# A change to a kernel

A Trainium2 kernel in raw Bass. Each change is traced through the code before it is run; then its result is given, and at the end why.

## The inputs

From the reference program:

~~~python
kernel_name = 'mk_perceiver_d2_seqx_r8_a295b5'
~~~

The reference program's inputs, by name, type and shape:

~~~text
x: float32 [16, 64, 512]
ctx_4096: float32 [16, 1601, 512]
L0_xattn_Wq: float32 [512, 512]
L0_xattn_Wk: float32 [512, 128]
L0_xattn_Wv: float32 [512, 128]
L0_xattn_Wo: float32 [512, 512]
L0_attn_A_log: float32 [512, 16]
L0_attn_D: float32 [512]
L0_attn_x_proj_w: float32 [48, 512]
L0_attn_dt_proj_w: float32 [512, 16]
L0_attn_dt_proj_b: float32 [512]
L0_ffn_w_gate: float32 [256, 512]
L0_ffn_s_wgate: float32 [256]
L0_ffn_w_up: float32 [256, 512]
L0_ffn_s_wup: float32 [256]
L0_ffn_w_down: float32 [512, 256]
L0_ffn_s_wdown: float32 [512]
L0_ffn_inv_gate: float32 [512]
L0_ffn_inv_up: float32 [512]
L0_ffn_inv_inter: float32 [256]
L1_xattn_Wq: float32 [1536, 512]
L1_xattn_Wk: float32 [384, 512]
L1_xattn_Wv: float32 [384, 512]
L1_xattn_Wo: float32 [512, 1536]
L1_attn_W_in: float32 [2048, 512]
L1_attn_conv_w: float32 [1024, 4]
L1_attn_conv_b: float32 [1024]
L1_attn_Wx: float32 [64, 1024]
L1_attn_dt_ln_w: float32 [32]
L1_attn_b_ln_w: float32 [16]
L1_attn_c_ln_w: float32 [16]
L1_attn_Wdt: float32 [1024, 32]
L1_attn_dt_bias: float32 [1024]
L1_attn_A: float32 [1024, 16]
L1_attn_D_param: float32 [1024]
L1_attn_W_out: float32 [512, 1024]
L1_ffn_W_base: float32 [512, 512]
L1_ffn_b_base: float32 [512]
L1_ffn_W_gate: float32 [8, 512]
L1_ffn_W_thr: float32 [512]
L1_ffn_b_thr: float32 [1]
L1_ffn_A_w: float32 [8, 16, 512]
L1_ffn_B_w: float32 [8, 512, 16]
~~~

## The kernel

This version passes the check below. Parts that the changes do not touch are left out, as marked.

~~~python
from contextlib import ExitStack
import concourse.bass as bass
from concourse import mybir
F32 = mybir.dt.float32
BF16 = mybir.dt.bfloat16
F32R = mybir.dt.float32r
ALU = mybir.AluOpType
ACT = mybir.ActivationFunctionType
AX_X = mybir.AxisListType.X
P = 128
B, S, D = 16, 64, 512
CTX = 1601
# ... lines 13 to 100 left out
class TileNorm:
# ... lines 102 to 136 left out
    def normalise(self, dve, t):
        dve.wait_ge(self.rstd_ready, t + 1)
        if t >= 2:
            dve.wait_ge(self.t_full, t - 1)
        self.nc.vector.tensor_scalar(self.xn[:, t % 2, :], self.X[:, t, :], self.mv[:, t, 0:1], self.rstd[:, t:t + 1],
                                     ALU.subtract, ALU.mult).then_inc(self.xn_ready, 1)
# ... lines 143 to 157 left out
        self.B = r.sb("Bn", [P, NR, HALF])
# ... lines 159 to 380 left out
def project_out(nc, consts, tag, X, XnT, o_scratch, rec_scratch, Wo, heads, hd):
    G = 4
    QT = 256
    with ExitStack() as stack:
# ... lines 385 to 398 left out
        with nc.Block() as block:
# ... lines 400 to 421 left out
            def _(dve):
# ... lines 423 to 427 left out
                for t in range(NPAIR):
# ... lines 429 to 435 left out
                    if t >= 3:
                        norm.normalise(dve, t - 3)
                for t in range(NPAIR - 2, NPAIR):
                    add(t)
                    norm.normalise(dve, t - 1)
                norm.normalise(dve, NPAIR - 1)
# ... lines 442 to 472 left out
def l0_attention(nc, consts, X, x_rows, ctx_in, Wq, Wk, Wv, k_scratch, q_scratch, o_scratch, den_scratch):
# ... lines 474 to 481 left out
    NC = len(CH)
    CTXP = CTX + 1
    NU = 4 * NC
    NX = NU + 1
# ... lines 486 to 491 left out
    def maxima(k):
        return range(min(NU, NU * k // 10), min(NU, NU * (k + 1) // 10))
    def projection(j, g, k):
        for c in range(NC if j + 1 < B else 0):
# ... lines 496 to 500 left out
            elif k // 3 == c:
# ... lines 502 to 506 left out
    with ExitStack() as stack:
# ... lines 508 to 524 left out
        e_full, e_free = r.sem("e_full"), r.sem("e_free")
        x_full, x_free = r.sem("x_full"), r.sem("x_free")
# ... lines 527 to 556 left out
        def step_body(first):
# ... lines 558 to 565 left out
            def nth_x(b, g, u):
                return u if first else NX * (2 * b + g - 1) + u
# ... lines 568 to 611 left out
            def drain(act, key):
# ... lines 613 to 620 left out
                elif kind == "V":
# ... lines 622 to 627 left out
            def read_maxima(dve, link, b, g, between=None):
                for u in range(NU):
# ... lines 630 to 633 left out
                    nc.vector.tensor_reduce(mxc[:, u % 4, :, u // 4], psX[:, x % 2, :, 0:w], axis=AX_X, op=ALU.max
                                            ).then_inc(x_free, 1)
                dve.wait_ge(x_free, nth_x(b, g, NU))
# ... lines 637 to 640 left out
                x = nth_x(b, g, NU)
# ... lines 642 to 646 left out
                ins.then_inc(x_free, 1)
            def maximum(pe, b, g, u):
# ... lines 649 to 651 left out
                if x >= 2:
                    pe.wait_ge(x_free, x - 1)
# ... lines 654 to 665 left out
            def max_rows(pe, b, g):
                x = nth_x(b, g, NU)
                pe.wait_ge(x_free, x - 1)
                pe.wait_ge(mp_ready, x // NX + 1)
# ... lines 670 to 704 left out
            def first_batch():
                with nc.Block() as block:
# ... lines 707 to 770 left out
                    def _(dve):
# ... lines 772 to 783 left out
                        for t in range(NPAIR):
                            norm.normalise(dve, t)
# ... lines 786 to 795 left out
                    def _(pe):
# ... lines 797 to 833 left out
                        for u in range(4 * (NC - 2), NU):
# ... lines 835 to 837 left out
            def all_batches():
                N = STEPS * B
                with nc.Block() as block:
# ... lines 841 to 887 left out
                    def _(act):
# ... lines 889 to 894 left out
                        for n in range(N):
# ... lines 896 to 905 left out
                            nc.scalar.activation(probs[0:KW[k], n % NPR, :, :].rearrange("p h q -> p (h q)"),
                                                 psE[0:KW[k], :], ACT.Exp, scale=HD ** -0.5).then_inc(e_free, 1)
# ... lines 908 to 922 left out
                    def _(pe):
                        def scores(n):
                            s, k = divmod(n, KT)
                            j, g = divmod(s, 2)
                            if n >= 1:
                                pe.wait_ge(e_free, n)
                            if k == 0 and s:
                                pe.wait_ge(x_free, nth_x(j, g, NU) + 1)
                            for pair in range(2):
                                for o in range(2):
                                    rows = slice(64 * o, 64 * o + ROWS)
                                    col = 512 * o + HQ * pair
                                    last = nc.tensor.matmul(psE[0:KW[k], col:col + HQ],
                                                            Kst[j % 2][rows, 2 * g + pair, P * k:P * k + KW[k]],
                                                            Qst[j % 2][rows, 2 * g + pair, :], start=True, stop=True)
                            last.then_inc(e_full, 1)
                        def weigh(n):
                            s, k = divmod(n, KT)
                            j, g = divmod(s, 2)
                            pe.wait_ge(e_free, n + 1)
                            if k == 0 and s:
                                pe.wait_ge(o_copied, s)
                            for c, (t0, nt) in enumerate(TILES):
                                if g == 0 and k == t0 and j:
                                    pe.wait_ge(y_free, nth_y(("T", j, c)) + 1)
                            for h in range(HG):
                                last = nc.tensor.matmul(psO[32 * h:32 * h + HD + 1, 0:HQ],
                                                        V[j % 2][0:KW[k], k, HG * g + h, :],
                                                        probs[0:KW[k], n % NPR, 2 * (h % 2) + h // 2, :],
                                                        start=(k == 0), stop=(k == KT - 1), skip_group_check=True,
                                                        tile_position=(0, 32 * h))
                            last.then_inc(probs_used, 1)
                        pe.wait_ge(sums_cleared, 1)
                        for n in range(N):
                            s, k = divmod(n, KT)
                            to = divmod(s + 1, 2)
                            units = maxima(k) if to[0] < B else ()
                            for u in units[:1]:
                                maximum(pe, *to, u)
                            scores(n)
                            for u in units[1:]:
                                maximum(pe, *to, u)
                            if n:
                                weigh(n - 1)
# ... lines 967 to 971 left out
                        weigh(N - 1)
# ... lines 973 to 1019 left out
def l0_mamba(nc, consts, X, A_log, Dw, xproj, dtw, dtb, bc_scratch, ffn_weights, project):
    R, CN = 16, D // P
    RN = R + 2 * N_STATE
    with ExitStack() as stack:
# ... lines 1024 to 1026 left out
        wdt = r.sb("wdt", [R, D])
# ... lines 1028 to 1048 left out
        with ExitStack() as inner:
# ... lines 1050 to 1053 left out
            with nc.Block() as block:
                @block.sync
                def _(sp):
                    sp.wait_ge(x_out, 2)
                    sp.dma_start(bc_scratch[:, :], xpT[R:RN, :]).then_inc(out_done, 16)
# ... lines 1059 to 1063 left out
                def _(pe):
# ... lines 1065 to 1071 left out
                    for k, c in enumerate(ORDER):
                        if k == CN - 1:
                            pe.wait_ge(b_out, 1)
                        for half in range(2):
                            last = nc.tensor.matmul(ps[:, 2 * c + half, :], wdt[:, bass.ts(c, P)],
                                                    xpT[0:R, bass.ts(half, 512)], start=True, stop=True)
# ... lines 1078 to 1140 left out
        scan_states(nc, consts, "BS", delta, du, duT, lambda t, n: Bt[:, t, R + n:R + n + 1], A, rows, 0, CN, XnT, lambda c: Dd[:, c:c + 1], yT)
# ... lines 1142 to 1184 left out
        link = Chain(pool, self.chain)
# ... lines 1186 to 1192 left out
def l0_ffn(nc, consts, X, W):
    I, IC = W.I, W.IC
    LIMIT = 10.0
    T = NPAIR
    with ExitStack() as stack:
# ... lines 1198 to 1221 left out
        with nc.Block() as block:
            @block.vector
            def _(dve):
# ... lines 1225 to 1229 left out
                def normalise(t):
                    dve.wait_ge(rstd_ready, t + 1)
                    if t >= 2:
                        dve.wait_ge(xg_ready, t - 1)
                        dve.wait_ge(xu_ready, t - 1)
                    nc.vector.tensor_scalar(xb[:, t % 2, :], X[:, t, :], mv[:, t, 0:1], rstd[:, t:t + 1],
                                            ALU.subtract, ALU.mult).then_inc(xb_ready, 1)
                    dve.wait_ge(xb_ready, t + 1)
                    if t == 0:
                        dve.wait_ge(W.loaded, 48)
                    if t >= 3:
                        dve.wait_ge(t_full, 2 * (t - 2))
                    nc.vector.tensor_tensor(xs[:, t % 3, 1, :], xb[:, t % 2, :], W.inv[1], ALU.mult
                                            ).then_inc(xu_ready, 1)
# ... lines 1244 to 1279 left out
                for k in range(-2, T + 3):
# ... lines 1281 to 1290 left out
                    if 0 <= k + 1 < T:
                        normalise(k + 1)
# ... lines 1293 to 1393 left out
                pe.wait_ge(W.split, 3)
                for k in range(1, T + 4):
                    if k - 1 < T:
                        transposes(k - 1)
                    if 0 <= k - 3 < T:
                        down(k - 3)
                    if k - 1 < T:
                        gate_and_up(k - 1)
                    if 0 <= k - 2 < T:
                        inner_transposes(k - 2)
        r.restart()
def l1_attention(nc, consts, X, ctx_in, Wq, Wk, Wv, Wo, q_scratch, o_scratch, x_scratch, xn_scratch):
    H, G, HD, T = 4, 4, 96, 3
    M = T * G
    SL = CTX + S
    NK = 14
    KWD = [119] * 13 + [118]
    K0 = [119 * k for k in range(NK)]
    KR = KWD[0]
    NQ = G * S
    NU = NK // 2
    TILES = [(0, 4), (4, 4), (8, 4), (12, 2)]
    CH = [(K0[k0], sum(KWD[k0:k0 + n])) for k0, n in TILES]
    NC = len(CH)
    NX = 2 * NC
    NKEY = T * NC
    NPR = 3
    QS = 6
    ident, identr = consts["ident"], consts["identr"]
    PASSES = [(c, a, a2) for c in range(DC) for a, a2 in ((0, 0), (0, 1), (1, 0))]
    def even(w):
        return w + w % 2
    def keys_of(j, c):
        return [("K", j, c, t) for t in range(T)]
    def values_of(j, *ks):
        return [("V", j, k) for k in ks]
    Y = []
    for c in range(NC):
        Y += keys_of(0, c)
    Y += values_of(0, *range(11)) + [("R", 0)] + values_of(0, 11)
    for j in range(B):
# ... lines 1435 to 1443 stand in the diff
    nth_v = {key: n for n, key in enumerate(key for key in Y if key[0] == "V")}
    with ExitStack() as stack:
        r = Region(nc, stack, "D")
        flat = X[:, :, :].rearrange("p t d -> p (t d)")
        qs = flat[:, 0:512 * QS].rearrange("p (n t) -> p n t", n=QS)
        Qraw = flat[:, 512 * QS:512 * QS + T * NQ].rearrange("p (m t) -> p m t", m=M)
        def over(name, shape):
            return nc.alloc_sbuf_tensor_at(f"D_{name}", shape, F32, offset=(nc.sbuf_base + 31) // 32 * 32)
        wk_parts = [r.sb(f"wk_{n}", [P, DC, H * HD], F32R) for n in ("hi", "lo")]
        wv_parts = [r.sb(f"wv_{n}", [P, DC, H * HD], F32R) for n in ("hi", "lo")]
        ctx_hi, ctx_lo, ctx_raw, wo, pairs = [], [], [], [], []
        for c, (k0, w) in enumerate(CH):
            if c < NC - 1:
                wo.append(over(f"wo{c}", [P, T, D]))
            ctx_hi.append(r.sb(f"ctx_hi{c}", [P, DC, even(w)], F32R))
            ctx_raw.append(over(f"ctx_raw{c}", [P, DC, even(w)]))
            if c == 0:
                wo_last = over("wo_last", [P, T, D])
            elif c < NC - 1:
                pairs.append(over(f"pair{c}", [P, M, P]))
            ctx_lo.append(r.sb(f"ctx_lo{c}", [P, DC, even(w)], F32R))
        wo.append(wo_last)
        K_parts = [r.sb(f"K_{n}", [P, T, even(SL)], F32R) for n in ("hi", "lo")]
        V = r.sb("V", [P, NK, H, HD])
        Q_parts = [[r.sb(f"Q_{n}{b}", [P, T, NQ], F32R) for n in ("hi", "lo")] for b in range(2)]
        MR = r.sb("MR", [P, NQ], F32R)
        mpz = r.sb("mpz", [P, 2, P], F32R)
        k_ones = r.sb("k_ones", [P, KR], F32R)
        ones = r.sb("ones", [P, 32])
        mxc = r.sb("mxc", [P, 2 * H, NC])
        nm = r.sb("nm", [P, 2 * H])
        recip = r.sb("recip", [P, NQ])
        pch, dch, made = r.sem("pool_chain"), r.sem("dve_chain"), r.sem("made")
        landed = [r.sem(f"landed{c}") for c in range(NC)]
        hi_done = [r.sem(f"hi_done{c}") for c in range(NC)]
        lo_done = [r.sem(f"lo_done{c}") for c in range(NC)]
        q_in, q_split = r.sem("q_in"), r.sem("q_split")
        y_full, k_done, v_done, mr_ready = r.sem("y_full"), r.sem("k_done"), r.sem("v_done"), r.sem("mr_ready")
        p_done = r.sem("p_done")
        e_full, e_free, x_full, x_free = r.sem("e_full"), r.sem("e_free"), r.sem("x_full"), r.sem("x_free")
        mp_ready, w_done, summed, den_done = r.sem("mp_ready"), r.sem("w_done"), r.sem("summed"), r.sem("den_done")
# ... lines 1485 to 1515 left out
        def split_queries(pool, link, j):
            pool.wait_ge(q_in, 16 * (j + 1))
            if j >= 2:
                pool.wait_ge(e_full, NU * (j - 1))
# ... lines 1520 to 1523 left out
        def value_out(act, j, k):
            act.wait_ge(y_full, nth_y[("V", j, k)] + 1)
            if j:
                act.wait_ge(w_done, NU * (j - 1) + k // 2 + 1)
            elif k == 0:
                act.wait_ge(xn_out, 16)
            nc.scalar.activation(V[0:KWD[k], k, :, :].rearrange("p h d -> p (h d)"),
                                 psY[0:KWD[k], nth_y[("V", j, k)] % 2, 0:H * HD], ACT.Copy).then_inc(v_done, 1)
        def keys_out(dve, link, j, c, t):
            n = nth_y[("K", j, c, t)]
            k0, w = CH[c]
            dve.wait_ge(y_full, n + 1)
            if j and t == 0:
                dve.wait_ge(e_full, NU * (j - 1) + min(2 * c + 2, NU))
            hi, lo = (part[:, t, k0:k0 + w] for part in K_parts)
            link(nc.vector.tensor_copy(hi, psY[:, n % 2, 0:w]))
            nc.vector.tensor_tensor(lo, psY[:, n % 2, 0:w], hi.bitcast(F32), ALU.subtract).then_inc(k_done, 1)
        def read_maxima(dve, j, u):
            c, a = divmod(u, 2)
            dve.wait_ge(x_full, NX * j + u + 1)
            nc.vector.tensor_reduce(mxc[:, H * a:H * a + H, c], psE[:, :, 0:CH[c][1]], axis=AX_X, op=ALU.max
                                    ).then_inc(x_free, 1)
        def minus_maxima(dve, link, j):
            dve.wait_ge(x_free, NX * (j + 1))
            link(nc.vector.tensor_reduce(nm[:, :], mxc[:, :, :], axis=AX_X, op=ALU.max, negate=True))
            part = [mpz[:, :, n:P:32] for n in range(2)]
            src = nm[:, :].rearrange("p (a h) -> p a h", a=2)
            link(nc.vector.tensor_copy(part[0], src))
            nc.vector.tensor_tensor(part[1], src, part[0].bitcast(F32), ALU.subtract).then_inc(mp_ready, 1)
        def rows_out(dve, j):
            n = nth_y[("R", j)]
            dve.wait_ge(y_full, n + 1)
            if j:
                dve.wait_ge(e_full, NU * j)
            nc.vector.tensor_copy(MR[:, :], psY[:, n % 2, 0:NQ]).then_inc(mr_ready, 1)
        def place(pe, key):
            n = nth_y[key]
            if n >= 2:
                kind, *which = Y[n - 2]
                if kind == "K":
                    j, c, t = which
                    pe.wait_ge(k_done, NKEY * j + T * c + t + 1)
                elif kind == "V":
                    pe.wait_ge(v_done, nth_v[Y[n - 2]] + 1)
                elif kind == "R":
                    pe.wait_ge(mr_ready, which[0] + 1)
                else:
                    pe.wait_ge(p_done, which[0] + 1)
            return psY[:, n % 2, :]
        def keys(pe, j, c, t):
            to = place(pe, ("K", j, c, t))
            if t == 0:
                pe.wait_ge(lo_done[c], j + 1)
            w = even(CH[c][1])
            parts = (ctx_hi[c], ctx_lo[c])
            for n, (d, a, a2) in enumerate(PASSES):
                last = nc.tensor.matmul(to[:, 0:w], wk_parts[a][:, d, bass.ts(t, P)], parts[a2][:, d, 0:w],
                                        start=(n == 0), stop=(n == len(PASSES) - 1))
            last.then_inc(y_full, 1)
        def values(pe, j, k):
            to = place(pe, ("V", j, k))
            c = chunk_of(k)
            at = slice(K0[k] - CH[c][0], K0[k] - CH[c][0] + KWD[k])
            parts = (ctx_hi[c], ctx_lo[c])
            for n, (d, a, a2) in enumerate(PASSES):
                last = nc.tensor.matmul(to[0:KWD[k], 0:H * HD], parts[a][:, d, at], wv_parts[a2][:, d, :],
                                        start=(n == 0), stop=(n == len(PASSES) - 1))
# ... lines 1591 to 1598 stand in the diff
                pe.wait_ge(q_split, j + 1)
            if a == 0:
                pe.wait_ge(k_done, NKEY * j + T * (c + 1))
            k0, w = CH[c]
            for t in range(T):
                for h in range(H):
                    rows = slice(32 * h, 32 * h + 32)
                    last = nc.tensor.matmul(psE[:, h, 0:even(w)], Q_parts[j % 2][0][rows, t, bass.ts(a, P)],
                                            K_parts[0][rows, t, k0:k0 + even(w)], start=(t == 0), stop=(t == T - 1))
            last.then_inc(x_full, 1)
        def rows_of_maxima(pe, j):
            to = place(pe, ("R", j))
            pe.wait_ge(mp_ready, j + 1)
            for a in range(2):
                last = nc.tensor.matmul(to[:, bass.ts(a, P)], mpz[:, a, :], identr[:, :], start=True, stop=True)
            last.then_inc(y_full, 1)
        with ExitStack() as inner:
            q = Region(nc, inner, "D0")
            wraw = q.sb("wraw", [P, 2, DC, H * HD])
            wq_in, w_split = q.sem("wq_in"), q.sem("w_split")
            x_out, q_full = q.sem("x_out"), q.sem("q_full")
            q_out = [q.sem(f"q_out{n}") for n in range(QS)]
            staged = [q.sem(f"staged{p}") for p in range(2)]
            XnT = V[:, :, :, :].rearrange("p k h d -> p (k h d)")[:, 0:DC * TOK].rearrange("p (c t) -> p c t", c=DC)
            w_in = [q.sem(f"w_in{n}") for n in range(2)]
            wv_hi = q.sem("wv_hi")
            nc.sync.dma_start(wraw[:, 0], Wk).then_inc(w_in[0], 16)
            load_ctx(nc.sync, 0, 0)
            nc.sync.dma_start(wraw[:, 1], Wv).then_inc(w_in[1], 16)
            for c in range(1, NC):
                load_ctx(nc.sync, 0, c)
            wq = q.sb("wq", [P, DC, M * P])
            psE = q.ps("psE", [P, H, 512])
            psY = q.ps("psY", [P, 2, 512])
            norm = TileNorm(nc, q, consts, X, XnT, lambda t: psE[:, t % H, :],
                            V[:, :, :, :].rearrange("p k h d -> p (k h d)")[:, DC * TOK:DC * TOK + 2 * D]
                            .rearrange("p (n d) -> p n d", n=2))
            N = 2 * M
            with nc.Block() as block:
                @block.sync
                def _(sp):
# ... lines 1640 to 1676 left out
                def _(act):
# ... lines 1678 to 1691 left out
                    for k in range(11):
                        value_out(act, 0, k)
                    high_part(act, 1, 0)
                    value_out(act, 0, 11)
                @block.vector
                def _(dve):
# ... lines 1698 to 1705 left out
                    for t in range(NPAIR):
                        norm.normalise(dve, t)
                    for c in range(NC):
                        for t in range(T):
                            keys_out(dve, link, 0, c, t)
# ... lines 1711 to 1720 left out
                    for u in range(NX):
# ... lines 1722 to 1725 left out
                def _(pe):
# ... lines 1727 to 1731 left out
                    for c in range(NC):
                        for t in range(T):
                            if c == NC - 1:
                                pe.wait_ge(made, 1)
                            keys(pe, 0, c, t)
# ... lines 1737 to 1749 left out
                    values(pe, 0, 0)
                    for u in range(NX):
                        maxima(pe, 0, u)
                        values(pe, 0, u + 1)
                    values(pe, 0, 9)
                    values(pe, 0, 10)
                    rows_of_maxima(pe, 0)
                    values(pe, 0, 11)
# ... lines 1758 to 1771 left out
        with nc.Block() as block:
# ... lines 1773 to 1795 left out
                sp.wait_ge(y_full, nth_y[("V", B - 1, 3)] + 1)
                load_wo(0)
                load_wo(3)
                sp.wait_ge(y_full, nth_y[("V", B - 1, 7)] + 1)
                load_wo(1)
                load_pair(0)
                sp.wait_ge(y_full, nth_y[("V", B - 1, 11)] + 1)
                load_wo(2)
                load_pair(1)
                sp.wait_ge(q_split, B)
                sp.dma_start(X[:, :, :], x_scratch).then_inc(x_in, 16)
                for u in range(2, NPAIR - 1):
                    load_pair(u)
                sp.wait_ge(o_out, 16 * (NPAIR - 1))
            @block.gpsimd
            def _(pool):
                link = Chain(pool, pch)
                link.n = 1
                for j in range(B - 1):
                    split_queries(pool, link, j + 1)
                    for c in range(1, NC):
                        low_part(pool, j + 1, c)
                    if j + 2 < B:
                        low_part(pool, j + 2, 0)
            @block.scalar
            def _(act):
                def exponentials(j, n):
                    N = NU * j + n
                    if N >= NPR:
                        act.wait_ge(w_done, N - NPR + 1)
                        act.wait_ge(summed, N - NPR + 1)
                    act.wait_ge(e_full, N + 1)
                    nc.scalar.activation(probs[0:KR, N % NPR, :, :].rearrange("p h q -> p (h q)"),
                                         psE[0:KR, :, :].rearrange("p h q -> p (h q)"), ACT.Exp, scale=HD ** -0.5
                                         ).then_inc(e_free, 1)
                for j in range(B):
                    nxt = j + 1
                    exponentials(j, 0)
                    value_out(act, j, 12)
                    value_out(act, j, 13)
                    for n in range(1, 4):
                        exponentials(j, n)
                        if nxt < B:
                            high_part(act, nxt, n)
                    if nxt < B:
                        value_out(act, nxt, 0)
                    exponentials(j, 4)
                    exponentials(j, 5)
                    if nxt < B:
                        value_out(act, nxt, 1)
                    exponentials(j, 6)
                    if nxt < B:
                        for k in range(2, 11):
                            value_out(act, nxt, k)
                        if nxt + 1 < B:
                            high_part(act, nxt + 1, 0)
                        value_out(act, nxt, 11)
            @block.vector
            def _(dve):
                link = Chain(dve, dch)
                link.n = 1 + NKEY + 2
                def add_up(j, n):
                    N = NU * j + n
                    tile = [probs[:, N % NPR, :, bass.ts(i, NQ)] for i in range(2)]
                    dve.wait_ge(e_free, N + 1)
                    rows = [KWD[2 * n + i] for i in range(2)]
                    if n == 0:
                        if j:
                            dve.wait_ge(den_done, j)
                        nc.vector.tensor_tensor(acc[0:KR, :, :], tile[0][0:KR], tile[1][0:KR], ALU.add
                                                ).then_inc(summed, 1)
                        return
                    dve.wait_ge(summed, N)
                    link(nc.vector.tensor_tensor(acc[0:KR, :, :], acc[0:KR, :, :], tile[0][0:KR], ALU.add))
                    nc.vector.tensor_tensor(acc[0:rows[1], :, :], acc[0:rows[1], :, :], tile[1][0:rows[1]], ALU.add
                                            ).then_inc(summed, 1)
                def normalise(j):
                    dve.wait_ge(den_done, j + 1)
                    link(nc.vector.reciprocal(recip[:, :], psO[:, T, :]))
                    if j >= 2:
                        dve.wait_ge(o_out, 16 * (j // 2))
                    nc.vector.tensor_tensor(OT[:, :, j % 2, :].rearrange("p (t g) q -> p t g q", t=T),
                                            psO[:, 0:T, :].rearrange("p t (g q) -> p t g q", g=G),
                                            recip[:, :].rearrange("p (g q) -> p g q", g=G).unsqueeze(1)
                                            .broadcast_to([P, T, G, S]), ALU.mult).then_inc(normed, 1)
                def residual(u):
                    n = nth_y[("P", u)]
                    dve.wait_ge(y_full, n + 1)
# ... lines 1884 to 1905 stand in the diff
                    keys_out(dve, link, nxt, 3, 0)
                    keys_out(dve, link, nxt, 3, 1)
                    read_maxima(dve, nxt, 5)
                    keys_out(dve, link, nxt, 3, 2)
                    read_maxima(dve, nxt, 6)
                    read_maxima(dve, nxt, 7)
                    minus_maxima(dve, link, nxt)
                    rows_out(dve, nxt)
                for n in range(4):
                    add_up(B - 1, n)
                dve.wait_ge(x_in, 16)
                for n in range(4, 7):
                    residual(n - 4)
                    add_up(B - 1, n)
                residual(3)
                normalise(B - 1)
                for u in range(4, NPAIR):
                    residual(u)
            @block.tensor
            def _(pe):
                def scores(j, n):
                    N = NU * j + n
# ... lines 1928 to 1935 stand in the diff
                    for i in range(2):
                        k = 2 * n + i
                        for t in range(T):
                            for lhs, rhs in ((K_parts[0], hi), (K_parts[0], lo), (K_parts[1], hi)):
                                for h in range(H):
                                    rows = slice(32 * h, 32 * h + 32)
                                    nc.tensor.matmul(psE[0:KR, h, bass.ts(i, NQ)], lhs[rows, t, K0[k]:K0[k] + KR],
                                                     rhs[rows, t, :], start=(t == 0 and lhs is K_parts[0] and rhs is hi),
                                                     stop=False)
                        for h in range(H):
                            rows = slice(32 * h, 32 * h + 32)
                            last = nc.tensor.matmul(psE[0:KR, h, bass.ts(i, NQ)], k_ones[rows, 0:KR], MR[rows, :],
                                                    start=False, stop=True)
                    last.then_inc(e_full, 1)
                def weigh(j, n):
                    N = NU * j + n
                    pe.wait_ge(e_free, N + 1)
                    pe.wait_ge(v_done, nth_v[("V", j, 2 * n + 1)] + 1)
                    if n == 0 and j:
                        pe.wait_ge(normed, j)
                    for i in range(2):
                        k = 2 * n + i
                        for t in range(T):
                            for h in range(H):
                                last = nc.tensor.matmul(psO[32 * h:32 * h + 32, t, :],
                                                        V[0:KWD[k], k, h, bass.ts(t, 32)],
                                                        probs[0:KWD[k], N % NPR, h, bass.ts(i, NQ)],
                                                        start=(k == 0 and t % 2 == 0), stop=(k == NK - 1),
                                                        skip_group_check=True, tile_position=(0, 32 * h))
                    last.then_inc(w_done, 1)
                def denominators(j):
                    pe.wait_ge(summed, NU * (j + 1))
                    for h in range(H):
                        last = nc.tensor.matmul(psO[32 * h:32 * h + 32, T, :], ones[0:KR, :], acc[0:KR, h, :],
                                                start=False, stop=True, skip_group_check=True,
                                                tile_position=(0, 32 * h))
                    last.then_inc(den_done, 1)
                def project(u):
                    to = place(pe, ("P", u))
                    if u == 0:
                        for n in range(NC):
                            pe.wait_ge(wo_in[n], 16)
                    if u < NPAIR - 1:
                        pe.wait_ge(pair_in[u % 2], 16 * (u // 2 + 1))
                    else:
                        pe.wait_ge(normed, B)
                    pair = pair_tile(u)
                    for n in range(M):
                        last = nc.tensor.matmul(to, pair[:, n, :], wo[n // T][:, n % T, :], start=(n == 0), stop=(n == M - 1))
                    last.then_inc(y_full, 1)
                for j in range(B - 1):
                    nxt = j + 1
# ... lines 1988 to 2034 stand in the diff
                values(pe, j, 13)
                for n in range(1, 4):
                    scores(j, n)
                    weigh(j, n - 1)
                project(0)
                for n in range(4, 7):
                    scores(j, n)
                    weigh(j, n - 1)
                    project(n - 3)
                weigh(j, 6)
                denominators(j)
                for u in range(4, NPAIR):
                    project(u)
        r.restart()
def l1_mamba(nc, consts, X, a, bc_scratch):
    DI, R, KC = 1024, 32, 4
    C = DI // P
    RN = R + 2 * N_STATE
    RMS_EPS = 1e-6
    PADDED = S + KC - 1
    CG = 4
    with ExitStack() as stack:
        r = Region(nc, stack, "E")
        U = r.sb("U", [P, C, TOK])
        Gt = r.sb("Gt", [P, C, TOK])
        PT_AT = 225248
        PT = nc.alloc_sbuf_tensor_at("E_PT", [P, TOK], F32, offset=PT_AT)
        PS = r.sb("PS", [P, TOK], F32R)
        A = r.sb("A", [P, C, N_STATE])
        cols = r.sb("cols", [P, C, KC + 3])
        ws = r.sb("ws", [P, DI], F32R)
        duT = r.sb("duT", [P, NPAIR, len(B_ON_PE) * P])
        pr = r.sb("pr", [P, NPAIR, RN])
        Dcol, dtb, cb = KC + 2, KC + 1, KC
        with ExitStack() as inner:
            q = Region(nc, inner, "E1")
            NW = 2
            Xhi, Xlo = q.sb("Xhi", [P, DC, TOK], F32R), q.sb("Xlo", [P, DC, TOK], F32R)
            raw = q.sb("raw", [P, DC, 2, C, P])
            whi, wlo = q.sb("whi", [P, NW, DC, 2, P], F32R), q.sb("wlo", [P, NW, DC, 2, P], F32R)
            up = q.sb("up", [P, 2, B, PADDED])
# ... lines 2076 to 2082 left out
            COPIES = (0, RN, RN + R)
# ... lines 2084 to 2086 left out
            GROUPS = ((0, R), (R, R + N_STATE), (R + N_STATE, RN))
# ... lines 2088 to 2100 left out
            for row in COPIES[1:]:
                nc.sync.dma_start(wx[:, :, row:row + R], a["L1_attn_Wx"][:, :, 0:R]).then_inc(wx_in, 16)
                nc.sync.dma_start(lnw[row:row + R, :], a["L1_attn_dt_ln_w"].rearrange("o n -> n o")).then_inc(wx_in, 16)
            for (lo, hi), name in zip(GROUPS, ("dt", "b", "c")):
                nc.sync.dma_start(lnw[lo:hi, :], a[f"L1_attn_{name}_ln_w"].rearrange("o n -> n o")).then_inc(wx_in, 16)
            for row in COPIES:
                nc.sync.dma_start(wdt[row:row + R, :], a["L1_attn_Wdt"]).then_inc(wdt_in, 16)
# ... lines 2108 to 2116 left out
            with nc.Block() as block:
# ... lines 2118 to 2224 left out
                def _(pool):
# ... lines 2226 to 2232 left out
                    nc.gpsimd.memset(wdt[R:RN, :], 0.0).then_inc(wdt_zero, 1)
# ... lines 2234 to 2239 left out
                    link(nc.gpsimd.memset(share[0:R, :], 0.0))
                    for row in COPIES:
                        link(nc.gpsimd.memset(share[0:R, row:row + R], 1.0 / R))
                    link(nc.gpsimd.memset(share[R:RN, :], 0.0))
                    link(nc.gpsimd.memset(share[R:RN, R:RN], 1.0 / N_STATE))
                    link(nc.gpsimd.affine_select(out=share[R:RN, R:R + N_STATE], in_=share[R:RN, R:R + N_STATE],
                                                 compare_op=ALU.is_ge, fill=0.0, base=N_STATE - 1,
                                                 pattern=[[0, N_STATE]], channel_multiplier=-1))
                    nc.gpsimd.affine_select(out=share[R:RN, R + N_STATE:RN], in_=share[R:RN, R + N_STATE:RN],
# ... lines 2249 to 2252 left out
                    link(nc.gpsimd.tensor_tensor(ws[RN:RN + R, :], wdt[RN:RN + R, :], ws[RN:RN + R, :].bitcast(F32),
# ... lines 2254 to 2260 left out
                def _(dve):
# ... lines 2262 to 2266 left out
                    for half in range(2):
                        first = 4 * half
                        norm.statistics_of(dve, range(first, first + 4))
                        norm.normalise(dve, first)
                        norm.normalise(dve, first + 1)
                        for t in (first, first + 1):
                            norm.normalise(dve, t + 2)
# ... lines 2274 to 2300 left out
                    for half in range(2):
                        dve.wait_ge(ps_hi, half + 1)
                        rest = slice(RN + R, P)
# ... lines 2304 to 2307 left out
        nc.sync.dma_start(bc_scratch[:, :], PT[R:RN, :]).then_inc(out_done, 16)
# ... lines 2309 to 2312 left out
        for g in range(C // CG):
            with ExitStack() as inner:
# ... lines 2315 to 2401 left out
                scan_states(nc, consts, f"ES{g}", delta, du, duT, lambda t, n: pr[:, t, R + n:R + n + 1], A[:, chunk, :], rows, 2 * N_STATE * g, CG, U[:, chunk, :],
                            lambda c: cols[:, CG * g + c, Dcol:Dcol + 1], U[:, chunk, :], Gt[:, chunk, :])
        def project(XnT):
            with ExitStack() as inner:
# ... lines 2406 to 2409 left out
                with nc.Block() as block:
                    @block.vector
                    def _(dve):
                        for t in range(NPAIR):
# ... lines 2414 to 2417 left out
                            if t:
                                norm.normalise(dve, t - 1)
                        norm.normalise(dve, NPAIR - 1)
# ... lines 2421 to 2445 left out
def l1_ffn(nc, consts, X, a, project):
    E, R = 8, 16
    SCALING, MAX_THRESHOLD = 2.0, 0.125
    SM = E * R + E + 1
    with ExitStack() as stack:
# ... lines 2451 to 2454 left out
        bw = r.sb("bw", [E * R, D])
# ... lines 2456 to 2464 left out
        T = NPAIR
# ... lines 2466 to 2469 left out
        hw = r.sb("hw", [P, T, E * R])
# ... lines 2471 to 2478 left out
        with nc.Block() as block:
# ... lines 2480 to 2513 left out
            def _(dve):
# ... lines 2515 to 2517 left out
                g = smalls[:, :, E * R:E * R + E]
# ... lines 2519 to 2541 left out
                for t in range(T):
                    nc.vector.tensor_tensor(hw[:, t, :].rearrange("p (e r) -> p e r", e=E),
                                            small(t)[:, 0:E * R].rearrange("p (e r) -> p e r", e=E),
                                            lg[:, t, 0:E].unsqueeze(2).broadcast_to([P, E, R]),
# ... lines 2546 to 2660 left out
~~~

## The check

Each version is built for the chip and then run in the instruction-level simulator with its race detector on. The run must end, and the outputs must be finite and agree with the reference within bounds. A version can fail by a data race, a semaphore race, a deadlock, NaN or inf, wrong values, a read of memory that it has not written, or a refusal by the build. The simulator fills memory that was never written with NaN and refuses most reads of bytes that still belong to an earlier tile. The race detector takes semaphore waits and drains, with what follows from them, as order. Queue order serves between TensorE's matmuls and transposes, except in the row-tile case below; on another engine it does not order a compute instruction's write after an earlier compute instruction's read, whatever the distance. It also counts as data races, when nothing orders them, two engines on one PSUM bank and 32-partition quadrant, reads included; two matmuls from different row tiles of one tiling mode into one bank and quadrant; and two Pool instructions in which different Q7 cores both read or both write the same 16 partitions, the cores being counted from each operand's start partition. A wait on an engine's compute instruction covers its earlier compute instructions. Most reads of SBUF or PSUM bytes last written under another tensor's name are refused, padding included.

## Change 1, to the kernel above

~~~diff
--- before.py
+++ after.py
@@ -1435,9 +1435,8 @@
         Y += values_of(j, 12, 13)
         n = j + 1
         if n < B:
-            Y += keys_of(n, 0) + values_of(n, 0) + keys_of(n, 1)[:2] + values_of(n, 1) + keys_of(n, 1)[2:]
-            Y += values_of(n, 2) + keys_of(n, 2) + values_of(n, 3) + keys_of(n, 3) + values_of(n, *range(4, 9))
-            Y += [("R", n)] + values_of(n, 9, 10, 11)
+            Y += keys_of(n, 0) + keys_of(n, 1) + values_of(n, 0) + keys_of(n, 2)[:1] + values_of(n, 1)
+            Y += keys_of(n, 2)[1:] + keys_of(n, 3) + values_of(n, *range(2, 10)) + [("R", n)] + values_of(n, 10, 11)
         else:
             Y += [("P", u) for u in range(NPAIR)]
     nth_y = {key: n for n, key in enumerate(Y)}
@@ -1591,8 +1590,8 @@
             last.then_inc(y_full, 1)
         def maxima(pe, j, u):
             c, a = divmod(u, 2)
-            if j and u in (0, 2):
-                pe.wait_ge(e_free, NU * (j - 1) + (4 if u == 0 else NU))
+            if j and u == 0:
+                pe.wait_ge(e_free, NU * j)
             elif u:
                 pe.wait_ge(x_free, NX * j + u)
             if u == 0:
@@ -1884,22 +1883,19 @@
                     nc.vector.tensor_tensor(X[:, u, :], psY[:, n % 2, :], X[:, u, :], ALU.add).then_inc(p_done, 1)
                 for j in range(B - 1):
                     nxt = j + 1
-                    add_up(j, 0)
-                    for n in range(1, 4):
+                    for n in range(NU):
                         add_up(j, n)
-                        keys_out(dve, link, nxt, 0, n - 1)
+                    for t in range(T):
+                        keys_out(dve, link, nxt, 0, t)
                     read_maxima(dve, nxt, 0)
+                    normalise(j)
+                    keys_out(dve, link, nxt, 1, 0)
+                    keys_out(dve, link, nxt, 1, 1)
                     read_maxima(dve, nxt, 1)
-                    keys_out(dve, link, nxt, 1, 0)
-                    add_up(j, 4)
-                    keys_out(dve, link, nxt, 1, 1)
-                    add_up(j, 5)
-                    add_up(j, 6)
                     keys_out(dve, link, nxt, 1, 2)
                     read_maxima(dve, nxt, 2)
                     keys_out(dve, link, nxt, 2, 0)
                     read_maxima(dve, nxt, 3)
-                    normalise(j)
                     keys_out(dve, link, nxt, 2, 1)
                     keys_out(dve, link, nxt, 2, 2)
                     read_maxima(dve, nxt, 4)
@@ -1928,8 +1924,6 @@
                     if n == 0:
                         pe.wait_ge(mr_ready, j + 1)
                         pe.wait_ge(x_free, NX * (j + 1))
-                    elif n == 4 and j + 1 < B:
-                        pe.wait_ge(x_free, NX * (j + 1) + 2)
                     else:
                         pe.wait_ge(e_free, N)
                     hi, lo = Q_parts[j % 2]
@@ -1988,47 +1982,41 @@
                     scores(j, 0)
                     values(pe, j, 12)
                     values(pe, j, 13)
-                    for n in range(1, 4):
+                    for n in range(1, NU):
                         scores(j, n)
                         weigh(j, n - 1)
-                        keys(pe, nxt, 0, n - 1)
-                    weigh(j, 3)
+                    for t in range(T):
+                        keys(pe, nxt, 0, t)
+                    weigh(j, NU - 1)
+                    denominators(j)
                     maxima(pe, nxt, 0)
+                    keys(pe, nxt, 1, 0)
+                    keys(pe, nxt, 1, 1)
+                    maxima(pe, nxt, 1)
+                    keys(pe, nxt, 1, 2)
                     values(pe, nxt, 0)
-                    maxima(pe, nxt, 1)
-                    keys(pe, nxt, 1, 0)
-                    scores(j, 4)
-                    keys(pe, nxt, 1, 1)
-                    scores(j, 5)
-                    weigh(j, 4)
+                    maxima(pe, nxt, 2)
+                    keys(pe, nxt, 2, 0)
                     values(pe, nxt, 1)
-                    scores(j, 6)
-                    weigh(j, 5)
-                    keys(pe, nxt, 1, 2)
-                    weigh(j, 6)
-                    maxima(pe, nxt, 2)
-                    values(pe, nxt, 2)
-                    keys(pe, nxt, 2, 0)
                     maxima(pe, nxt, 3)
-                    denominators(j)
                     keys(pe, nxt, 2, 1)
                     keys(pe, nxt, 2, 2)
-                    values(pe, nxt, 3)
                     maxima(pe, nxt, 4)
                     keys(pe, nxt, 3, 0)
                     keys(pe, nxt, 3, 1)
                     maxima(pe, nxt, 5)
                     keys(pe, nxt, 3, 2)
-                    values(pe, nxt, 4)
+                    for k in range(2, 5):
+                        values(pe, nxt, k)
                     maxima(pe, nxt, 6)
-                    values(pe, nxt, 5)
-                    values(pe, nxt, 6)
+                    for k in range(5, 8):
+                        values(pe, nxt, k)
                     maxima(pe, nxt, 7)
-                    values(pe, nxt, 7)
                     values(pe, nxt, 8)
+                    values(pe, nxt, 9)
                     rows_of_maxima(pe, nxt)
-                    for k in range(9, 12):
-                        values(pe, nxt, k)
+                    values(pe, nxt, 10)
+                    values(pe, nxt, 11)
                 j = B - 1
                 scores(j, 0)
                 values(pe, j, 12)
~~~

### Trace

1. The hunks in order.
 - `Y`: reorders the key, value and row entries of batch n. This changes `nth_y`, so the psY slot `n % 2` and the y_full targets for batches 1 and up.
 - `maxima`: for j > 0, u = 0 now waits e_free for NU * j. The special wait at u = 2 becomes the x_free wait.
 - DVE loop: all seven `add_up(j, n)` run first, then keys_out and read_maxima, with `normalise(j)` after read_maxima 0.
 - `scores`: the branch for n == 4, which waited on x_free, is gone. Every n > 0 waits e_free for N.
 - PE loop: scores 1 to 6 run in one loop, then the three chunk 0 keys of nxt, `weigh(j, NU - 1)`, denominators, and maxima, the other keys and values in a new order.
 No tile, bank or semaphore is added. No hunk touches the second `@block.scalar` body.

2. Does the new Y follow the PE's order? Y for n gives K0 (3), K1 (3), V0, K2[0], V1, K2[1], K2[2], K3 (3), V2 to V9, R, V10, V11. The PE issues keys 0 (3), keys 1,0 and 1,1, keys 1,2, values 0, keys 2,0, values 1, keys 2,1 and 2,2, keys 3 (3), values 2 to 4, 5 to 7, 8, 9, rows, 10, 11. The two sequences are equal, so y_full counts identify the right unit.

3. Positions for batches 0 and 1. Batch 0 has 12 keys (0 to 11), V0 to V10 (12 to 22), R at 23, V11 at 24, then V12 and V13 at 25 and 26. Batch 1 starts with K0 at 27 to 29, K1 at 30 to 32, V0 at 33, K2[0] at 34, V1 at 35. `place` at V0 waits for the reader of entry 31, K(1,1,1), which is a k_done count. DVE serves it in the same key order, so the ring itself is consistent.

4. psE after the removed waits. In `scores`, n = 0 waits `x_free, NX * (j + 1)`, that is, after all maxima reads of batch j. n ≥ 1 waits `e_free, N`, the exp of the preceding scores. The maxima of nxt now all come after the scores of j, and maxima 0 waits e_free for NU * nxt, which for nxt = 1 is 7 and covers exp(0, 6). Maxima 2 waits x_free for NX + 2, the read of maxima 1. No psE access is left loose by the dropped branch.

5. K_parts. `keys_out` waits e_full for NU * (j - 1) + min(2c + 2, NU), so chunk 0 of batch 1 waits 2 and chunk 3 waits 7. Scores n reads tiles 2n and 2n + 1, and chunk c holds tiles 4c to 4c + 3, so 2c + 2 counts cover it. This hazard closes on `dve.wait_ge(e_full, ...)`.

6. Now the engine that was not edited. The ACT order for j = 0, nxt = 1 is: `exponentials(j, 0)`, value_out 12, value_out 13, exponentials 1 to 3 with high_part, then
   `if nxt < B: value_out(act, nxt, 0)`
   followed by `exponentials(j, 4)`, `exponentials(j, 5)`, `value_out(act, nxt, 1)`, `exponentials(j, 6)`.
 So ACT wants V(1, 0) produced before it computes exp(0, 4). Does the PE still produce it by then?

7. The PE by hand for j = 0.
 - scores 0, values 12 and 13: e_full 1, y_full 27.
 - n = 1: scores waits e_free 1; weigh 0 waits e_free 1.
 - n = 2: scores waits e_free 2, then weigh 1.
 - n = 3: scores waits e_free 3, then weigh 2.
 - n = 4: scores waits e_free 4, which exp(0, 3) supplies. e_full becomes 5. weigh(0, 3) also needs e_free 4 and goes.
 - n = 5: scores waits `pe.wait_ge(e_free, N)` with N = 5. That count comes only from exp(0, 4).

8. ACT by hand. After exp(0, 3) e_free is 4. The next call that can wait on the new order is value_out(1, 0): `act.wait_ge(y_full, nth_y[("V", j, k)] + 1)` is y_full ≥ 34. The PE has made 27 increments, and its next seven (K0, K1 and V0 of batch 1) stand after the loop `for n in range(1, NU)`, later in its in-order stream than scores(0, 5). So ACT waits for y_full 34 while the PE waits for e_free 5, and exp(0, 4) is behind ACT's wait. Each waits on the other.

9. Could another engine break the cycle? y_full is incremented only by matmuls in keys, values, rows_of_maxima and project, all on the PE. In the printed lines e_free is incremented only by ACT's exp. In the loop DVE stands at add_up(0, 4), which waits `dve.wait_ge(e_free, N + 1)` = 5, and it increments neither. Pool only runs splits and low parts. Nothing supplies either count.

10. Did the former order avoid this? It placed `maxima(pe, nxt, 0)` and `values(pe, nxt, 0)` right after `weigh(j, 3)` and before `scores(j, 4)`. Maxima 0 waited only for e_free 4, so V0 was ready with four exps done. `values(pe, nxt, 1)` likewise stood before `scores(j, 6)`, matching ACT's second value_out. The removed interleaving was the counterpart of ACT's order, and ACT kept it.

11. Anything failing sooner? Before this block batch 0 takes the same path: Y for batch 0 is unchanged, and for j = 0 `maxima` uses the same `elif u` branch as before. In the loop the first four exps, scores 0 to 4 and weigh 0 to 3 keep their e_free, v_done and mr_ready waits. add_up 0 to 3 on DVE wait e_free N + 1 and, past n = 0, `summed`. probs slot reuse at exp 3 waits w_done 1 and summed 1, which weigh(0, 0) and add_up(0, 0) give. The bodies of high_part and low_part are left out; if one of them blocked, the result would still be a stop.

12. A remaining place: DVE now runs `normalise(j)` before keys_out(1, 0), waiting den_done, and the PE issues denominators before maxima 0. That order agrees, but the run never gets there.

13. Weighing: the finding is certain on every schedule, in the first trip of the batch loop, with no race or bad value seen ahead of it. ACT would be expected to stop at y_full 34, the PE at e_free 5 and DVE at e_free 5. The forecast is a deadlock.

Verdict before the run: it deadlocks (chance of passing: 2 in 100).

### Result

The version deadlocked.

~~~text
DeadlockException: Deadlock detected!
simulate(): machine quiescent with 41 timeline(s) still parked — deadlock:
  core 0 I-18235: parked on SemWait { wait: SyncWait { sync_type: semaphore, id: 245, ant_name: Some("D_y_full"), wait_mode: sem_ge_imm, wait_value: Some(43), wait_reg: None }, receive_overhead_ns: 0 }
  core 0 I-18442: parked on SemWait { wait: SyncWait { sync_type: semaphore, id: 235, ant_name: Some("D_hi_done0"), wait_mode: sem_ge_imm, wait_value: Some(3), wait_reg: None }, receive_overhead_ns: 35 }
  core 0 I-18655: parked on SemWait { wait: SyncWait { sync_type: semaphore, id: 245, ant_name: Some("D_y_full"), wait_mode: sem_ge_imm, wait_value: Some(34), wait_reg: None }, receive_overhead_ns: 4 }
  core 0 I-20016: parked on SemWait { wait: SyncWait { sync_type: semaphore, id: 251, ant_name: Some("D_e_free"), wait_mode: sem_ge_imm, wait_value: Some(5), wait_reg: None }, receive_overhead_ns: 11 }
  core 0 I-22314: parked on SemWait { wait: SyncWait { sync_type: semaphore, id: 251, ant_name: Some("D_e_free"), wait_mode: sem_ge_imm, wait_value: Some(5), wait_reg: None }, receive_overhead_ns: 29 }
[cut]
~~~

## Why change 1 failed

Another version passed the same check. Against the failing version:

~~~diff
--- before.py
+++ after.py
@@ -1836,15 +1836,11 @@
                         exponentials(j, n)
                         if nxt < B:
                             high_part(act, nxt, n)
-                    if nxt < B:
-                        value_out(act, nxt, 0)
                     exponentials(j, 4)
                     exponentials(j, 5)
-                    if nxt < B:
-                        value_out(act, nxt, 1)
                     exponentials(j, 6)
                     if nxt < B:
-                        for k in range(2, 11):
+                        for k in range(11):
                             value_out(act, nxt, k)
                         if nxt + 1 < B:
                             high_part(act, nxt + 1, 0)
~~~

The rule is in the code: ACT and the PE each run their list in order, so an engine stopped at a wait supplies nothing later.

In the first trip (j = 0) ACT finishes `exponentials(j, 3)` and reaches the unedited `value_out(act, nxt, 0)`. Its wait is `nth_y[("V", j, k)] + 1`; the new `Y` puts V(1, 0) at entry 33, hence `D_y_full` 34, as the message prints. The PE has made 27 increments. Its next seven, six keys and V0, now follow the whole `for n in range(1, NU)` loop, and there `scores(0, 5)` waits `pe.wait_ge(e_free, N)` for 5. Only `exponentials(0, 4)` gives that, and it stands behind ACT's wait. The two `D_e_free` 5 entries are likely the PE's and DVE's `add_up(0, 4)`.

The kernel before the change had `values(pe, nxt, 0)` ahead of `scores(j, 4)` and `values(pe, nxt, 1)` ahead of `scores(j, 6)`, which matched ACT.

The repair drops both early `value_out` calls and starts the later loop at k = 0, so all seven exps come first. This cures the cycle. The second deletion is needed too: `value_out(act, nxt, 1)` before exp 6 would wait for a unit that the PE issues after `weigh(j, NU - 1)`, which needs exp 6.

A chip would hang as well: the Trainium skill's hang debugging page names unsatisfiable semaphore waits as a cause.

The trace in hindsight. The forecast was right, by the real cause. Step 8 decided it, on the ACT order set down in step 6; the message confirms its 34 and 5.

Step 5 has one slip: "chunk c holds tiles 4c to 4c + 3" is false for chunk 3, since `TILES` ends in `(12, 2)` and that chunk holds tiles 12 and 13. Its `min(2c + 2, NU)` of 7 still covers them. Step 11 has another: scores 4 does not keep its wait, since the change replaces its `x_free` wait by `pe.wait_ge(e_free, N)`; that count of 4 comes from exp 3, so the forecast is untouched.

Step 11 touched the left-out bodies of high_part and low_part without resting the verdict on them. The result settles that the run reached the fourth exp and that the stop came there. The trace named no second fault.

To carry over. When one engine's units are moved across a loop, recheck the engine whose list was not edited: for each of its waits, confirm that the producer can issue that unit without needing an increment that stands behind the wait.
